# Layer one's late FFN weights: loading and high/low splitting in two batches, with scalar and gpsimd work reordered around them

A Trainium2 kernel in raw Bass, reviewed for correctness before it was run.

## The reference

~~~python
import numpy as np
import jax
import jax.numpy as jnp
def _softmax(x, axis=-1):
    return jax.nn.softmax(x, axis=axis)
def _gelu(x):
    return jax.nn.gelu(x, approximate=True)
def _silu(x):
    return jax.nn.silu(x)
def _sigmoid(x):
    return jax.nn.sigmoid(x)
def _layernorm(x, axis=-1, eps=1e-05):
    m = jnp.mean(x, axis=axis, keepdims=True)
    v = jnp.var(x, axis=axis, keepdims=True)
    return (x - m) / jnp.sqrt(v + eps)
def _scatter_add(tgt, idx, src, axis=0):
    return tgt.at[idx].add(src)
def _segment_sum(src, seg, n):
    return jax.ops.segment_sum(src, seg, n)
kernel_name = 'mk_prb_d2_jaxref_r8_2960ca'
def setup_inputs(seed: int=0):
    np.random.seed(seed)
    _w = jnp.asarray
    def _L0_attn_setup():
        import jax, jax.numpy as jnp
        import numpy as np
        BATCH, SEQ, HIDDEN = (2, 512, 512)
        HEADS, HEAD_DIM, BLOCK = (32, 128, 32)
        LAYER_IDX, N_LAYERS = (1, 32)
        EPS = 1e-05
        def _decays():
            base = 1.0 / 2.0 ** (8.0 / HEADS)
            exponent = jnp.arange(HEADS, dtype=jnp.float32) + 1.0
            factor = 1.0 - LAYER_IDX / (N_LAYERS - 1 + 1e-05) + 1e-05
            slope = (base ** exponent * factor)[:, None, None]
            r = jnp.arange(BLOCK, dtype=jnp.float32) + 1.0
            q_decay = jnp.exp(-slope * r[:, None])
            k_decay = jnp.exp(-slope * (BLOCK - r)[:, None])
            diff = r[:, None] - r[None, :]
            diag = slope[None] * diff[None, None]
            diag = jnp.where(diag >= 0, -diag, -jnp.inf)
            diag_decay = jnp.exp(diag)
            block_decay = jnp.exp(-slope * BLOCK)
            return (q_decay, k_decay, diag_decay, block_decay)
        key = jax.random.key(seed)
        ks = jax.random.split(key, 5)
        s = 0.02
        return {'hidden_states': jax.random.normal(ks[0], (BATCH, SEQ, HIDDEN), jnp.float32), 'qkv_w': jax.random.normal(ks[1], (3 * HEADS * HEAD_DIM, HIDDEN), jnp.float32) * s, 'out_w': jax.random.normal(ks[2], (HIDDEN, HEADS * HEAD_DIM), jnp.float32) * s, 'gate_w': jax.random.normal(ks[3], (HEADS * HEAD_DIM, HIDDEN), jnp.float32) * s, 'norm_w': jnp.ones((HEADS * HEAD_DIM,), jnp.float32)}
    _L0_attn_in = _L0_attn_setup()
    def _L0_ffn_setup():
        import jax, jax.numpy as jnp
        import numpy as np
        DIM = 512
        INTER = 128
        E = 16
        GROUPS = 4
        LIM = 2
        K = 2
        SHARED_INTER = 2 * INTER
        SCALE = 1.0
        key = jax.random.key(seed)
        ks = jax.random.split(key, 16)
        def n(k, shape, s=0.02):
            return jax.random.normal(k, shape, jnp.float32) * s
        return {'x': jax.random.normal(ks[0], (1, 256, DIM), jnp.float32), 'router_w': n(ks[1], (DIM, E)), 'router_b': n(ks[2], (E,)), 'router_bias': n(ks[3], (E,), 1.0), 'ew1': n(ks[4], (E, DIM, INTER)), 'eb1': n(ks[5], (E, INTER)), 'ew2': n(ks[6], (E, DIM, INTER)), 'eb2': n(ks[7], (E, INTER)), 'ew3': n(ks[8], (E, INTER, DIM)), 'eb3': n(ks[9], (E, DIM)), 'sw1': n(ks[10], (DIM, SHARED_INTER)), 'sb1': n(ks[11], (SHARED_INTER,)), 'sw2': n(ks[12], (DIM, SHARED_INTER)), 'sb2': n(ks[13], (SHARED_INTER,)), 'sw3': n(ks[14], (SHARED_INTER, DIM)), 'sb3': n(ks[15], (DIM,))}
    _L0_ffn_in = _L0_ffn_setup()
    def _L1_attn_setup():
        import jax, jax.numpy as jnp
        import numpy as np
        H = 512
        D = H // 4
        key = jax.random.key(seed)
        k1, k2, k3, k4, k5 = jax.random.split(key, 5)
        x = jax.random.normal(k1, (4, 512, H), dtype=jnp.float32)
        s_in = 1.0 / np.sqrt(H)
        Wqkv = jax.random.normal(k2, (H, 3 * D), dtype=jnp.float32) * s_in
        bqkv = jax.random.normal(k3, (3 * D,), dtype=jnp.float32) * 0.01
        Wo = jax.random.normal(k4, (D, H), dtype=jnp.float32) * (1.0 / np.sqrt(D))
        bo = jax.random.normal(k5, (H,), dtype=jnp.float32) * 0.01
        return {'x': x, 'Wqkv': Wqkv, 'bqkv': bqkv, 'Wo': Wo, 'bo': bo}
    _L1_attn_in = _L1_attn_setup()
    def _L1_ffn_setup():
        import jax, jax.numpy as jnp
        import numpy as np
        BATCH, SEQ, D = (2, 256, 512)
        K, TOPK, RANK = (64, 16, 16)
        ALPHA = 32.0
        SCALING = ALPHA / RANK
        key = jax.random.key(seed)
        k1, k2, k3, k4 = jax.random.split(key, 4)
        x = jax.random.normal(k1, (BATCH, SEQ, D), dtype=jnp.float32)
        A = jax.random.normal(k2, (K, RANK, D), dtype=jnp.float32) * 0.02
        B = jax.random.normal(k3, (K, D, RANK), dtype=jnp.float32) * 0.02
        Wr = jax.random.normal(k4, (K, D), dtype=jnp.float32) * 0.02
        return {'x': x, 'A': A, 'B': B, 'Wr': Wr}
    _L1_ffn_in = _L1_ffn_setup()
    _d = {'L0_attn_hidden_states': _L0_attn_in['hidden_states'], 'L0_attn_qkv_w': _L0_attn_in['qkv_w'], 'L0_attn_out_w': _L0_attn_in['out_w'], 'L0_attn_gate_w': _L0_attn_in['gate_w'], 'L0_attn_norm_w': _L0_attn_in['norm_w'], 'L0_ffn_router_w': _L0_ffn_in['router_w'], 'L0_ffn_router_b': _L0_ffn_in['router_b'], 'L0_ffn_router_bias': _L0_ffn_in['router_bias'], 'L0_ffn_ew1': _L0_ffn_in['ew1'], 'L0_ffn_eb1': _L0_ffn_in['eb1'], 'L0_ffn_ew2': _L0_ffn_in['ew2'], 'L0_ffn_eb2': _L0_ffn_in['eb2'], 'L0_ffn_ew3': _L0_ffn_in['ew3'], 'L0_ffn_eb3': _L0_ffn_in['eb3'], 'L0_ffn_sw1': _L0_ffn_in['sw1'], 'L0_ffn_sb1': _L0_ffn_in['sb1'], 'L0_ffn_sw2': _L0_ffn_in['sw2'], 'L0_ffn_sb2': _L0_ffn_in['sb2'], 'L0_ffn_sw3': _L0_ffn_in['sw3'], 'L0_ffn_sb3': _L0_ffn_in['sb3'], 'L1_attn_Wqkv': _L1_attn_in['Wqkv'], 'L1_attn_bqkv': _L1_attn_in['bqkv'], 'L1_attn_Wo': _L1_attn_in['Wo'], 'L1_attn_bo': _L1_attn_in['bo'], 'L1_ffn_A': _L1_ffn_in['A'], 'L1_ffn_B': _L1_ffn_in['B'], 'L1_ffn_Wr': _L1_ffn_in['Wr']}
    _x0 = _d['L0_attn_hidden_states']
    _d['L0_attn_hidden_states'] = jax.random.normal(jax.random.fold_in(jax.random.key(seed), 1), (8, 256, 512), dtype=_x0.dtype)
    del _x0
    return _d
def reference(L0_attn_hidden_states, L0_attn_qkv_w, L0_attn_out_w, L0_attn_gate_w, L0_attn_norm_w, L0_ffn_router_w, L0_ffn_router_b, L0_ffn_router_bias, L0_ffn_ew1, L0_ffn_eb1, L0_ffn_ew2, L0_ffn_eb2, L0_ffn_ew3, L0_ffn_eb3, L0_ffn_sw1, L0_ffn_sb1, L0_ffn_sw2, L0_ffn_sb2, L0_ffn_sw3, L0_ffn_sb3, L1_attn_Wqkv, L1_attn_bqkv, L1_attn_Wo, L1_attn_bo, L1_ffn_A, L1_ffn_B, L1_ffn_Wr):
    def _L0_attn_ref(hidden_states, qkv_w, out_w, gate_w, norm_w):
        import jax, jax.numpy as jnp
        import numpy as np
        BATCH, SEQ, HIDDEN = (2, 512, 512)
        HEADS, HEAD_DIM, BLOCK = (32, 128, 32)
        LAYER_IDX, N_LAYERS = (1, 32)
        EPS = 1e-05
        def _decays():
            base = 1.0 / 2.0 ** (8.0 / HEADS)
            exponent = jnp.arange(HEADS, dtype=jnp.float32) + 1.0
            factor = 1.0 - LAYER_IDX / (N_LAYERS - 1 + 1e-05) + 1e-05
            slope = (base ** exponent * factor)[:, None, None]
            r = jnp.arange(BLOCK, dtype=jnp.float32) + 1.0
            q_decay = jnp.exp(-slope * r[:, None])
            k_decay = jnp.exp(-slope * (BLOCK - r)[:, None])
            diff = r[:, None] - r[None, :]
            diag = slope[None] * diff[None, None]
            diag = jnp.where(diag >= 0, -diag, -jnp.inf)
            diag_decay = jnp.exp(diag)
            block_decay = jnp.exp(-slope * BLOCK)
            return (q_decay, k_decay, diag_decay, block_decay)
        b, s, _ = hidden_states.shape
        h, d, bs = (HEADS, HEAD_DIM, BLOCK)
        nb = s // bs
        q_decay, k_decay, diag_decay, block_decay = _decays()
        qkv = jax.nn.silu(hidden_states @ qkv_w.T)
        qkv = qkv.reshape(b, s, h, 3, d)
        q = jnp.moveaxis(qkv[:, :, :, 0], 2, 1)
        k = jnp.moveaxis(qkv[:, :, :, 1], 2, 1)
        v = jnp.moveaxis(qkv[:, :, :, 2], 2, 1)
        def to_blocks(x):
            return jnp.moveaxis(x.reshape(b, h, nb, bs, d), 2, 0)
        qb, kb, vb = (to_blocks(q), to_blocks(k), to_blocks(v))
        def step(kv, blk):
            cq, ck, cv = blk
            scores = jnp.einsum('bhnd,bhmd->bhnm', cq, ck) * diag_decay
            intra = jnp.einsum('bhnm,bhmd->bhnd', scores, cv)
            inter = jnp.einsum('bhnd,bhde->bhne', cq * q_decay, kv)
            kv_next = kv * block_decay + jnp.einsum('bhnd,bhne->bhde', ck * k_decay, cv)
            return (kv_next, intra + inter)
        kv0 = jnp.zeros((b, h, d, d), hidden_states.dtype)
        _, out_blocks = jax.lax.scan(step, kv0, (qb, kb, vb))
        attn = jnp.moveaxis(out_blocks, 0, 2)
        attn = attn.reshape(b, h, s, d).transpose(0, 2, 1, 3).reshape(b, s, h * d)
        xf = attn.astype(jnp.float32)
        xf = xf * jax.lax.rsqrt(jnp.mean(xf * xf, axis=-1, keepdims=True) + EPS)
        normed = norm_w * xf.astype(attn.dtype)
        gate = jax.nn.sigmoid(hidden_states @ gate_w.T)
        return gate * normed @ out_w.T
    def _L0_ffn_ref(x, router_w, router_b, router_bias, ew1, eb1, ew2, eb2, ew3, eb3, sw1, sb1, sw2, sb2, sw3, sb3):
        import jax, jax.numpy as jnp
        import numpy as np
        DIM = 512
        INTER = 128
        E = 16
        GROUPS = 4
        LIM = 2
        K = 2
        SHARED_INTER = 2 * INTER
        SCALE = 1.0
        shape = x.shape
        xt = x.reshape(-1, DIM)
        T = xt.shape[0]
        logits = xt @ router_w + router_b
        scores = jax.nn.softmax(logits.astype(jnp.float32), axis=-1) + router_bias
        g = scores.reshape(T, GROUPS, E // GROUPS)
        _, gidx = jax.lax.top_k(g.max(axis=-1), LIM)
        keep = jnp.zeros((T, GROUPS), bool).at[jnp.arange(T)[:, None], gidx].set(True)
        masked = jnp.where(keep[:, :, None], g, -jnp.inf).reshape(T, E)
        _, idx = jax.lax.top_k(masked, K)
        vals = (jnp.take_along_axis(scores, idx, axis=1) * SCALE).astype(x.dtype)
        gate = jnp.zeros((T, E), x.dtype).at[jnp.arange(T)[:, None], idx].add(vals)
        def step(y, p):
            w1, b1, w2, b2, w3, b3, ge = p
            h = jax.nn.silu(xt @ w1 + b1) * (xt @ w2 + b2)
            return (y + ge[:, None] * (h @ w3 + b3), None)
        y, _ = jax.lax.scan(step, jnp.zeros_like(xt), (ew1, eb1, ew2, eb2, ew3, eb3, gate.T))
        z = jax.nn.silu(xt @ sw1 + sb1) * (xt @ sw2 + sb2) @ sw3 + sb3
        return (y + z).reshape(shape)
    def _L1_attn_ref(x, Wqkv, bqkv, Wo, bo):
        import jax, jax.numpy as jnp
        import numpy as np
        H = 512
        D = H // 4
        B, S, C = x.shape
        d = C // 4
        qkv = jnp.einsum('bsc,cf->bsf', x, Wqkv) + bqkv
        qkv = qkv.reshape(B, S, 3, d)
        q, k, v = (qkv[:, :, 0], qkv[:, :, 1], qkv[:, :, 2])
        scale = 1.0 / jnp.sqrt(jnp.float32(d)).astype(x.dtype)
        attn = jnp.einsum('bqd,bkd->bqk', q, k) * scale
        attn = jax.nn.softmax(attn, axis=-1)
        out = jnp.einsum('bqk,bkd->bqd', attn, v)
        return jnp.einsum('bqd,dc->bqc', out, Wo) + bo
    def _L1_ffn_ref(x, A, B, Wr):
        import jax, jax.numpy as jnp
        import numpy as np
        BATCH, SEQ, D = (2, 256, 512)
        K, TOPK, RANK = (64, 16, 16)
        ALPHA = 32.0
        SCALING = ALPHA / RANK
        prefix = x.shape[:-1]
        xf = x.reshape(-1, x.shape[-1])
        N = xf.shape[0]
        scores = xf @ Wr.T
        top_vals, top_idx = jax.lax.top_k(scores, TOPK)
        gates = jax.nn.softmax(top_vals, axis=-1)
        G = jnp.zeros((N, K), xf.dtype).at[jnp.arange(N)[:, None], top_idx].set(gates)
        h = jnp.einsum('nd,krd->nkr', xf, A)
        out = jnp.einsum('nkr,kdr->nd', h * G[:, :, None], B)
        return (out * SCALING).reshape(*prefix, -1)
    x = L0_attn_hidden_states
    xn = _layernorm(x, axis=-1)
    x = x + _L0_attn_ref(xn, L0_attn_qkv_w, L0_attn_out_w, L0_attn_gate_w, L0_attn_norm_w) + _L0_ffn_ref(xn, L0_ffn_router_w, L0_ffn_router_b, L0_ffn_router_bias, L0_ffn_ew1, L0_ffn_eb1, L0_ffn_ew2, L0_ffn_eb2, L0_ffn_ew3, L0_ffn_eb3, L0_ffn_sw1, L0_ffn_sb1, L0_ffn_sw2, L0_ffn_sb2, L0_ffn_sw3, L0_ffn_sb3)
    xn = _layernorm(x, axis=-1)
    x = x + _L1_attn_ref(xn, L1_attn_Wqkv, L1_attn_bqkv, L1_attn_Wo, L1_attn_bo) + _L1_ffn_ref(xn, L1_ffn_A, L1_ffn_B, L1_ffn_Wr)
    return x
_drawn_inputs = setup_inputs
def setup_inputs(seed=0):
    import zlib
    import numpy as np
    out = dict(_drawn_inputs(seed))
    spreads = {'L0_attn_norm_w': (1.0, 0.2)}
    factors = {'L0_ffn_router_w': 8.0,
     'L0_ffn_router_b': 188.473,
     'L0_ffn_eb1': 8.0,
     'L0_ffn_eb2': 8.0,
     'L0_ffn_sb1': 34.896,
     'L0_ffn_sb2': 34.097,
     'L0_ffn_sb3': 2.806,
     'L1_attn_bqkv': 6.473,
     'L1_attn_bo': 7.254,
     'L1_ffn_A': 3.648,
     'L1_ffn_B': 3.499,
     'L1_ffn_Wr': 4.041}
    for name, (base, spread) in spreads.items():
        noise = np.random.default_rng([zlib.crc32(name.encode()), seed]).standard_normal(out[name].shape)
        drawn = base * np.exp(spread * noise) if base else spread * noise
        out[name] = jnp.asarray(drawn.astype(out[name].dtype))
    for name, factor in factors.items():
        out[name] = (out[name] * factor).astype(out[name].dtype)
    return out
~~~

## The kernel before

This version passed the check below.

Parts that the change does not touch are left out, as marked.

~~~python
import math
from contextlib import ExitStack
import numpy as np
import concourse.bass as bass
from concourse import mybir
F32 = mybir.dt.float32
F32R = mybir.dt.float32r
I32 = mybir.dt.int32
ALU = mybir.AluOpType
ACT = mybir.ActivationFunctionType
AX_X = mybir.AxisListType.X
P = 128
B, S, D = 8, 256, 512
T = B * S
NT = T // P
KC = D // P
GT = 512
NG = T // GT
TPG = GT // P
EPS = 1e-5
H, DH = 32, 128
NP_ = H // 2
SEC = KC * P
NSEC = 6
WCOLS = NSEC * SEC + 2 * SEC
OCOLS = 2 * D
MC = S + P
GROWS = 3 * 32
E, INTER, GROUPS = 16, 128, 4
K1, RANK = 64, 16
NR = K1 * RANK // P
NEG = -3.0e38
L_R = 3 * SEC
L_O = L_R + KC * K1
L_A = L_O + D
L_B = L_A + NR * SEC
L_USED = L_B + NR * D
SLOT_T = 256
CHOSEN = 2
NTILES = E + (CHOSEN * T - E) // SLOT_T
SLOTS = NTILES * SLOT_T
PIECE_A, PIECE = 2 * P, 192
PIECES_A = NR * SEC // PIECE_A
PIECES = PIECES_A + L_A // PIECE
L_ALL = L_USED
LATE_COLS = D
STEP = next(n for n in range(9, NTILES) if math.gcd(n, NTILES) == 1)
BACK = pow(STEP, -1, NTILES)
ROUND = 1.5 * 2.0 ** 23
NTHR = T // SLOT_T
C_TRI, C_ONES, C_EARLY, C_THR, C_TILE = 0, P, 2 * P, 2 * P + E * E, 2 * P + E * E + NTHR
C_ALL = C_TILE + NTILES
LINE, HOME = 1024, 256
def at_home(at):
    return at + (HOME - at) % LINE
class Chain:
    def __init__(self, eng, sem, n=0):
        self.eng, self.sem, self.n = eng, sem, n
    def link(self, ins):
        self.n += 1
        ins.then_inc(self.sem, 1)
        self.eng.wait_ge(self.sem, self.n)
def rsqrt(v, a_sem, n, chain, var, root, rstd):
    v.wait_ge(a_sem, n)
    chain.link(v.reciprocal(rstd, root))
    chain.link(v.tensor_tensor(rstd, rstd, var, ALU.mult))
    chain.link(v.tensor_tensor(root, root, rstd, ALU.add))
    chain.link(v.tensor_scalar(root, root, 0.5, None, ALU.mult))
    chain.link(v.reciprocal(rstd, root))
def three_passes(pe, out, parts, start, stop):
    n = len(parts)
    for i, (wh, wl, mh, ml) in enumerate(parts):
        pe.matmul(out, wh, mh, start=start and i == 0, stop=False, skip_group_check=True)
        pe.matmul(out, wh, ml, start=False, stop=False, skip_group_check=True)
        ins = pe.matmul(out, wl, mh, start=False, stop=stop and i == n - 1, skip_group_check=True)
    return ins
def two_layers(nc, x, w_pairs, o_pairs, decay, norm_w, router_w, router_rows, route_consts, token_ids, zeros, shared_w,
               shared_o, shared_b, ex, b3, l1_w, b_qkv, b_o, sel, ident_in, out):
    x_tiles = x.rearrange("b (s p) d -> (b s) p d", p=P)
    out_tiles = out.rearrange("b (s p) d -> (b s) p d", p=P)
    xn_dram = nc.dram_tensor("xn_rows", (T, D), F32, kind="Internal").ap()
    x1_dram = nc.dram_tensor("x1_rows", (HT, D), F32, kind="Internal").ap()
    token_slots = nc.dram_tensor("token_slots", (SLOTS, 1), I32, kind="Internal").ap()
    y_slots = nc.dram_tensor("y_slots", (SLOTS, D), F32, kind="Internal").ap()
    with ExitStack() as top:
        ident = top.enter_context(nc.sbuf_tensor("ident", [P, P], F32))
        slot_of = top.enter_context(nc.sbuf_tensor("slot_of", [P, CHOSEN, NT], I32))
        gate_of = top.enter_context(nc.sbuf_tensor("gate_of", [P, CHOSEN, NT], F32))
        expert_of = top.enter_context(nc.sbuf_tensor("expert_of", [P, NTILES], I32))
        token_at = top.enter_context(nc.sbuf_tensor("token_at", [P, SLOTS // P], I32))
        acc_at = -(-nc.sbuf_base // 32) * 32
        acc = top.enter_context(nc.sbuf_tensor("acc", [P, NT, D], F32))
        assert acc_at % LINE == HOME
        table_in = top.enter_context(nc.semaphore("token_table_in"))
        w1_at = at_home(nc.sbuf_top - 2 * 4 * L_ALL - LINE + 1)
        w1h, w1l = (nc.alloc_sbuf_tensor_at(f"l1_w{c}", [P, L_ALL], F32R, offset=w1_at + 4 * L_ALL * i)
                    for i, c in enumerate("hl"))
        w1_late = nc.alloc_sbuf_tensor_at("l1_w_late", [P, L_USED - L_B], F32, offset=w1_at + 4 * (L_ALL + L_B))
        experts_in = (ex, l1_w, xn_dram, y_slots, ident, expert_of, token_at, table_in, w1h, w1l)
        layer_one_in = (w1h, w1l, w1_late, l1_w, b_qkv, b_o, ident, acc, slot_of, gate_of, y_slots, out_tiles)
        with ExitStack() as ctx:
            attention(nc, ctx, x_tiles, xn_dram, x1_dram, token_slots, w_pairs, o_pairs, decay, norm_w, router_w,
# ... lines 103 to 256 left out
FACTORS = {1: (A11, B11), 2: (A12, B21), 3: (S4, B22), 4: (A22, T4), 5: (S1, T1), 6: (S2, T2), 7: (S3, T3)}
BANK = {1: 0, 2: 0, 5: 2, 3: 2, 6: 1, 7: 1, 4: 1}
ORDER = (1, 5, 6, 2, 7, 3, 4)
WBLK = 2 * P
WSEC = 7 * WBLK
RAW = 2 * SEC
HT = T // 2
HTILES = HT // P
UNITS = NP_
TOTAL = {"pe_p": 456, "pe_s": 128, "pe_av": 64, "pe_out": 136, "pe_sums": 1, "a_c": 388, "a_sq": 64,
# ... lines 267 to 270 left out
GROUP_OF = ((0, 0), (1, 0), (0, 2), (1, 2))
PIECE_N, SCORE_N = (1, 2, 5, 7), (3, 4, 6, 8)
class Round:
    SPLIT = {"front0": {"v": 2, "q": 6, "k": 10, "g": 14}, "front1": {"q": 4, "k": 8, "v": 10, "g": 14},
# ... lines 275 to 277 left out
    SUMMED = {"front0": {"q": 4, "k": 8, "g": 12}, "front1": {"q": 4, "k": 8, "g": 12}, "first": {"q": 4, "k": 8},
              "second": {"g": 4, "q": 8, "k": 12}, "even": {"g": 4, "v0": 8, "v1": 12, "q": 16, "k": 20},
              "odd": {"g": 4, "q": 8, "k": 12}}
    READY = {"second": (-4, 0, 6, 8), "even": (-4, 0, 6, 14), "odd": (-4, 0, 6), "end": (-4, 0)}
    PLACE = {"front0": {"q": 0, "k": 1, "g": 2, "v": 3}, "front1": {"q": 0, "k": 1, "g": 2, "v": 3},
# ... lines 283 to 317 left out
    def arrived(self, what):
        if self.even:
            return {"g": self.m * 2 + 1, "v0": self.m * 3 + 1, "v1": self.m * 3 + 2}.get(what, self.m * 2 + 2)
        if self.odd:
            return {"g": self.m * 3 + 2, "q": self.m * 3 + 3, "k": self.m * 2 + 3}[what]
# ... lines 323 to 325 left out
FRONT = [Round(f"front{h}") for h in range(2)]
FIRST, SECOND, END = (Round(k) for k in ("first", "second", "end"))
def zero(n):
    return isinstance(n, int) and n == 0
def attention(nc, ctx, x_tiles, xn_dram, x1_dram, token_slots, w_pairs, o_pairs, decay, norm_w, router_w,
# ... lines 331 to 333 left out
    def sb(name, shape, dt=F32):
        return ctx.enter_context(nc.sbuf_tensor(name, shape, dt))
    def sem(name):
        return ctx.enter_context(nc.semaphore(name))
# ... lines 338 to 407 left out
    def pair_section(p, j):
        cols = w_pairs[p]
        if j == 2:
            return cols[:, 0:NSEC * SEC].rearrange("q (t r c) -> q t r c", t=2, r=3)[:, :, 2, :]
        return cols[:, NSEC * SEC:WCOLS] if j == "v" else cols[:, 3 * j * SEC:(3 * j + 2) * SEC]
    def values_part(m, t, k):
        return w_pairs.rearrange("(m t) q c -> t m q c", t=2)[t][m][:, NSEC * SEC:WCOLS].rearrange("q (f k c) -> q f k c", f=2, k=2)[:, :, k, :]
# ... lines 415 to 513 left out
    with ExitStack() as inner:
        ps = [inner.enter_context(nc.psum_tensor(f"bank{i}", [P, GT], F32)) for i in range(8)]
# ... lines 516 to 541 left out
        dma_rows = [sem(f"dma_rows{g}") for g in range(2)]
        def bring(sp, r, what, src):
            place = r.place(what)
            to = w_in[:, place * WSEC:place * WSEC + RAW]
            if what == "g":
                to = to.rearrange("q (t c) -> q t c", t=2)
            sp.dma_start(to, src).then_inc(dma_w[place], 16)
        def bring_values(sp, r, k):
            place = r.place(f"v{k}")
# ... lines 551 to 554 left out
        def front():
# ... lines 556 to 602 left out
            def section_high(a, what, *pieces):
                for i in pieces:
                    if i == 0:
                        a.wait_ge(p_comb, FRONT[0].summed(what))
                    cols = piece(FRONT[0].place(what), i)
                    a.copy(wh[:, cols], w_in[:, cols]).then_inc(w_hi, 1)
            def vector(v):
                first[0].statistics(v, rows[0:TPG], arrived=s_x[0])
# ... lines 611 to 623 left out
            def gpsimd(pool):
                pool.memset(ones, 1.0)
                pool.wait_ge(ln_xn, 1)
                for i in range(2):
                    cols = piece(3, i)
                    pool.wait_ge(w_hi, i + 1)
                    pool.tensor_tensor(wl[:, cols], w_in[:, cols], wh[:, cols].bitcast(F32), ALU.subtract).then_inc(w_lo, 1)
                pool.wait_ge(dma_w[0], 16)
                add_up(pool, 0, p_comb, 0)
# ... lines 633 to 640 left out
                for j in range(2):
                    for i in range(4):
                        cols = piece(j, i)
                        pool.wait_ge(w_hi, FRONT[0].split("qk"[j]) - 3 + i)
                        pool.tensor_tensor(wl[:, cols], w_in[:, cols], wh[:, cols].bitcast(F32),
                                           ALU.subtract).then_inc(w_lo, 1)
            return {"sync": sync, "tensor": tensor, "scalar": scalar, "vector": vector, "gpsimd": gpsimd,
                    "section_high": section_high}
        def half(h):
            last = h == 1
            def wait(eng, sem_, n):
                eng.wait_ge(sem_, n + h * TOTAL.get(sem_.name, 0))
            if last:
                router = Routing(logits, rrows, consts, far[:, 4 * D:8 * D], small, sem)
# ... lines 655 to 680 left out
            V_ORDER = (0, 3, 2, 1)
# ... lines 682 to 803 left out
            def tensor(pe):
# ... lines 805 to 1070 left out
                if last:
                    square_sums()
                    pe.wait_ge(v_b3, 1)
                    pe.wait_ge(a_gt, NG)
                    pe.wait_ge(v_gt, NG)
                def shared_out(t):
                    if t == 0:
# ... lines 1078 to 1118 left out
            def scalar(a):
# ... lines 1120 to 1127 left out
                def take(r, j, what):
# ... lines 1129 to 1156 left out
                    else:
                        wait(a, pe_p, product_n(r, j, {"a": 2, "c": 3, "b": 4}[what]))
                    src = {"a": pj[0], "c": pj[2], "b": pj[1], "e": t5}[what]
                    if r.end:
                        a.activation(ysc[j]["ac".index(what)], src[:], ACT.Silu, bias=sbias[:, j:j + 1]).then_inc(a_c, 1)
                    else:
                        a.activation(dest(j, what), src[:], ACT.Tanh if j == 2 else ACT.Silu,
                                     scale=0.5 if j == 2 else 1.0).then_inc(a_c, 1)
                def take_v(r, i):
# ... lines 1166 to 1179 left out
                def split(r, what, *pieces):
                    for i in pieces:
                        cols = piece(r.place(what), i)
                        if i == 0 and what == "v":
                            wait(a, dma_w[3], 16 * r.arrived(what))
                        elif i == 0:
                            wait(a, p_comb, r.summed(what))
                        a.copy(wh[:, cols], w_in[:, cols]).then_inc(w_hi, 1)
                def split_o(n, i):
                    if i == 0:
# ... lines 1190 to 1424 left out
                for what in "qk":
                    for i in range(4):
                        cols = piece(FRONT[1].place(what), i)
                        if i == 0:
                            a.wait_ge(p_comb, TOTAL["p_comb"] + FRONT[1].summed(what))
                        a.copy(wh[:, cols], w_in[:, cols]).then_inc(w_hi, 1)
            def vector(v):
                (lead_rows, lead_weights), rest = experts["vector"](v) if last else ((None, None), None)
# ... lines 1433 to 1508 left out
                def shared_product(j, t):
                    if t:
                        wait(v, a_c, taken_n(END, "c", j))
                        wait(v, v_c, summed_n(END, j, "e"))
                        src = t5
                    else:
                        wait(v, pe_p, product_n(END, j, 4))
                        src = pj[1]
                    v.scalar_tensor_tensor(ysc[j][t], src[:], sbias[:, 2 + j:3 + j], ysc[j][t], ALU.add,
                                           ALU.mult).then_inc(v_sh, 1)
                def mean_square():
# ... lines 1520 to 1727 left out
            def gpsimd(pool):
# ... lines 1729 to 1732 left out
                def low(r, what, half=h):
                    pieces = 2 if what == "v" else 4
                    for i in range(pieces):
                        pool.wait_ge(w_hi, r.split(what) + (half * TOTAL["w_hi"] - pieces + i + 1))
                        cols = piece(r.place(what), i)
                        pool.tensor_tensor(wl[:, cols], w_in[:, cols], wh[:, cols].bitcast(F32), ALU.subtract).then_inc(
                            w_lo, 1)
                def add_low(r, what, half=h):
                    add(r, what, half)
                    low(r, what, half)
                def low_o(r, what="o"):
                    high, out, src = (soh, sol, so_in) if what == "so" else (oh, ol, o_in)
                    for i in range(2):
                        c = slice(i * GT, (i + 1) * GT)
                        wait(pool, w_hi, r.split(what) + (i - 1))
                        pool.tensor_tensor(out[:, c], src[:, c], high[:, c].bitcast(F32), ALU.subtract).then_inc(w_lo, 1)
                def add_squares(u, g):
                    wait(pool, a_sq, 4 * u + g + 1)
# ... lines 1751 to 1872 left out
        with nc.Block() as block:
# ... lines 1874 to 1890 left out
            def _(pool):
                for part in parts:
                    part["gpsimd"](pool)
def routed_experts(nc, new_sem, at, ps, ex, l1_w, xn_dram, y_slots, ident, expert_of, token_at, table_in, w1h, w1l,
                   blocks_end, blocks_used):
    end = at
# ... lines 1897 to 1961 left out
    def split_parts(i, a, b, a_first):
        if of_a(i, a_first):
            to = [w[:, L_A:L_B].rearrange("p (k r m) -> p k r m", k=KC, r=NR)[:, 2 * b:2 * b + 2, :, bass.ds(a * RANK, RANK)]
                  for w in (w1h, w1l)]
            return to, l1raw[b][:, 0:PIECE_A].rearrange("p (k m r) -> p k r m", k=2, r=NR)
        c = piece(i, a_first)
        return [w[:, c] for w in (w1h, w1l)], l1raw[b][:, 0:PIECE]
    def sync(sp):
        def expert(i):
# ... lines 1971 to 1989 left out
        def run(r, b, a_first=True):
# ... lines 1991 to 2001 left out
            elif is_tile:
                sp.wait_ge(a_y, i + 1)
                sp.wait_ge(v_y, i + 1)
                sp.dma_start(y_tiles[i], yb[n][:]).then_inc(dma_y[n], 16)
            is_piece, i, _, n = tile(r, b, 2, PIECES)
            if is_piece:
                load_piece(i, n, a_first)
# ... lines 2009 to 2057 left out
    def scalar(a):
        def run(r, b, a_first=True):
# ... lines 2060 to 2070 left out
            if is_tile:
# ... lines 2072 to 2074 left out
                for j in range(2):
                    a.copy(eh[n][:, w(j)], raw12[n][:, w(j)]).then_inc(a_hi, 1)
            is_piece, k, half_k, nk = tile(r, b, 0, PIECES)
            if is_piece:
                (high, _), raw = split_parts(k, half_k, nk, a_first)
# ... lines 2080 to 2123 left out
    def gpsimd(pool):
        def indices(i, n):
            pool.wait_ge(table_in, 1)
            pool.tensor_copy(cur[n][:], token_at[:, bass.ds(i * 2, 2)]).then_inc(p_cur, 1)
            pool.wait_ge(p_cur, i + 1)
        def gather(n):
            for s in range(2):
                pool.indirect_dma_start(xin[n][:, s, :], None, xn_dram,
                                        bass.IndirectOffsetOnAxis(ap=cur[n][:, s:s + 1], axis=0),
                                        bounds_check=T - 1, oob_is_err=False).then_inc(dma_x[n], 16)
        def lead():
# ... lines 2135 to 2138 left out
            for b in range(2):
                indices(b, b)
                gather(b)
        def run(r, b, a_first=True):
            is_tile, i, half, n = tile(r, b, 4)
            if is_tile:
                wait(pool, dma_x[n], half * 32)
                indices(i, n)
                pool.wait_ge(pe_xt, i * 2 - 2)
            is_piece, k, half_k, nk = tile(r, b, -1, PIECES)
            if is_piece:
                (high, low), raw = split_parts(k, half_k, nk, a_first)
                pool.wait_ge(a_l1, k + 1)
                pool.tensor_tensor(low, raw, high.bitcast(F32), ALU.subtract).then_inc(lo_l1, 1)
            if is_tile:
                gather(n)
            is_3, i3, _, n3 = tile(r, b, 1)
            if is_3:
# ... lines 2157 to 2162 left out
def layer_one(nc, new_sem, at, ps, w1h, w1l, w1_late, l1_w, b_qkv, b_o, ident, acc, slot_of, gate_of, y_slots, out_tiles,
# ... lines 2164 to 2170 left out
    def sem(name):
        return new_sem(name)
    wq, wr, wo, wb = ((w1h[:, a:b], w1l[:, a:b])
                          for a, b in ((0, L_R), (L_R, L_O), (L_O, L_A), (L_B, L_USED)))
    stage = sb("l1_stage", [P, TPG, D])
# ... lines 2176 to 2188 left out
    hf = sb("l1_hf", [P, GT])
    hh = [sb(f"l1_hh{i}", [P, GT], F32R) for i in range(2)]
    hl = [sb(f"l1_hl{i}", [P, GT], F32R) for i in range(2)]
    sr = sb("l1_sr", [P, TPG, K1])
    left = [sb(f"l1_left{i}", [P, TPG, K1]) for i in range(2)]
    top8 = sb("l1_top8", [P, 2, TPG, 8])
    bq = sb("l1_bq", [P, 3])
    nm = sb("l1_nm", [P, TPG])
    rz = sb("l1_rz", [P, TPG])
    stat = sb("l1_stat", [P, TPG, 6])
    mv = sb("l1_mv", [P, TPG, 2])
    var = sb("l1_var", [P, TPG])
    root = sb("l1_root", [P, TPG])
    rstd = sb("l1_rstd", [P, TPG])
    mx = sb("l1_mx", [P, TPG])
    sm = sb("l1_sum", [P, TPG])
    unused = sb("l1_unused", [P, 1])
    assert end <= at_home(nc.sbuf_top - 2 * 4 * L_ALL - LINE + 1)
    mb, hb, ob = ps[0:2], ps[2:4], ps[4:8]
    dma_c = sem("l1_dma_c")
    SCALE = float(np.float32(1.0) / np.sqrt(np.float32(DH)))
    names = ("pe_h", "pe_m", "pe_out", "a_qkv", "a_vt", "a_st", "a_exp", "a_rexp", "a_gh", "a_pt", "a_oh", "a_hh",
             "v_chain", "v_r", "v_nm", "v_max", "v_prob", "v_g", "v_ol", "v_hf", "v_hl", "v_fin",
             "v_var", "a_root", "v_xn", "a_xh", "v_xl", "p_bo", "v_comb", "dma_out")
    q = {n: sem(f"l1_{n}") for n in names}
    dma_y = [[sem(f"l1_dma_y{i}_{t}") for t in range(TPG)] for i in range(CHOSEN)]
    dma_bo = sem("l1_dma_bo")
    by_rank = [w[:, L_A:L_B].rearrange("p (k r m) -> p r k m", k=KC, r=NR) for w in (w1h, w1l)]
    by_gate = l1_w[:, L_B:L_USED].rearrange("(b r) (a d) -> r a b d", r=RANK, d=D)
    dma_late, a_late, lo_late = late
    late_cols = [(slice(L_B + k * LATE_COLS, L_B + (k + 1) * LATE_COLS), slice(k * LATE_COLS, (k + 1) * LATE_COLS))
                 for k in range(NR)]
    late_high = {("score", 0, 0): (0, 1, 2), ("scores_t", 0, 0): (3, 4, 5), ("score", 0, 1): (6, 7)}
    def rows_of(g, i, t):
        if i:
            return pt[t - 2][:] if t >= 2 else pr[:, 2 * t:2 * t + 2, :].rearrange("p a s -> p (a s)")
        return stage[:, t, :]
    events = []
    for g in range(NG + 1):
        mix = [[("hid", g - 1, j), ("mix", g - 1, j)] if g else [] for j in range(NR)]
        if g:
            mix[1] = mix[1][1:]
            mix[0] = mix[0][1:] if g == 1 else [("hid", g - 1, 1)] + mix[0][1:]
        if g == 0:
            events += [("rows", 0, 0), ("rows", 0, 1), ("stats", 0, 0), ("norm", 0, 0), ("rows", 0, 2), ("xt", 0, 0), ("xt", 0, 1)]
            events += [("rows", 0, 3), ("part", 0, 0), ("stats", 0, 1), ("part", 0, 1), ("part", 0, 2)]
            events += [("norm", 0, 1), ("xt", 0, 2), ("xt", 0, 3), ("score", 0, 0), ("part", 0, 3), ("part", 0, 4)]
            events += [("scores_t", 0, 0), ("part", 0, 5), ("route", 0, 0), ("vt", 0, 0), ("score", 0, 1), ("hid", 0, 0)]
            events += [("top", 0, 0), ("probs", 0, 0), ("probs", 0, 1), ("top", 0, 1), ("hid", 0, 1), ("top", 0, 2)]
            events += [("attend", 0, 0), ("gates", 0, 0)]
        elif g < NG:
            if g == 1:
                events += mix[0] + [("combine", g, 0)] + mix[1] + [("combine", g, 1)]
            else:
                events += [("combine", g, 0)] + mix[0] + [("combine", g, 1)] + mix[1]
            events += [("stats", g, 0)] + mix[2] + [("norm", g, 0)] + mix[3] + [("xt", g, 0), ("xt", g, 1)]
            events += mix[4] + [("xt", g, 2), ("xt", g, 3)] + mix[5]
            events += [("qkv", g, 2), ("qkv", g, 0), ("scores_t", g, 0), ("qkv", g, 1), ("route", g, 0), ("vt", g, 0)]
            events += [("score", g, 0), ("score", g, 1)] + mix[6] + [("top", g, 0)] + mix[7]
            events += [("probs", g, 0), ("probs", g, 1), ("hid", g, 0), ("top", g, 1), ("top", g, 2)]
            events += [("attend", g, 0), ("gates", g, 0)]
        else:
            events += sum(mix, [])
    quiet = ("combine", "rows", "stats", "norm", "top")
    QKV = (2, 0, 1)
    h_fill, h_taken, m_fill, m_taken = {}, [], {}, []
    for what, g, i in events:
        if what in ("qkv", "part", "hid"):
            h_fill[what, g, i] = len(h_taken)
            h_taken.append({"part": (q["a_qkv"], i + 1), "qkv": (q["a_qkv"], 3 * g + (i + 1) % 3 + 4),
                            "hid": (q["v_hf"], NR * g + i + 1)}[what])
        if what not in ("qkv", "part", "hid", "mix") and what not in quiet:
            m_fill[what, g, i] = len(m_taken)
            m_taken.append({"route": (q["v_r"], g + 1), "vt": (q["a_vt"], g + 1),
                            "score": (q["a_exp"], 2 * g + i + 1), "scores_t": (q["a_st"], g + 1), "gates": (q["a_gh"], g + 1),
                            "probs": (q["a_pt"], 2 * g + i + 1), "attend": (q["v_ol"], g + 1),
                            "xt": (q["v_xl"], KC * g + i + 1)}[what])
# ... lines 2266 to 2269 left out
    def tensor(pe):
# ... lines 2271 to 2275 left out
        def outputs(g, i):
            pe.wait_ge(q["v_hl"], NR * g + i + 1)
            if g == 0:
                pe.wait_ge(lo_late, PIECES + i + 1)
            c = slice(i * D, (i + 1) * D)
            for t in range(TPG):
                m = slice(t * P, (t + 1) * P)
                ins = three_passes(pe, ob[t][:], [(hh[i % 2][:, m], hl[i % 2][:, m], wb[0][:, c], wb[1][:, c])],
                                   False, i == NR - 1)
                if i == NR - 1:
                    ins.then_inc(q["pe_out"], 1)
        def attended(g, first, last):
# ... lines 2288 to 2293 left out
        for what, g, i in events:
# ... lines 2295 to 2327 left out
            if what == "mix":
                if i == 0:
                    attended(g, 0, TPG)
                else:
                    outputs(g, i - 1)
                if i == NR - 1:
                    outputs(g, i)
                continue
            bank = fill(mb, m_fill, m_taken, (what, g, i))
            if what == "scores_t":
                parts = [(wr[0][:, k * K1:(k + 1) * K1], wr[1][:, k * K1:(k + 1) * K1], xh[g % 2][:, k, :],
                          xl[g % 2][:, k, :]) for k in range(KC)]
# ... lines 2340 to 2351 left out
                    ins = pe.transpose(bank[:, t * P:(t + 1) * P], stage[:, tile, k * P:(k + 1) * P], ident[:])
            elif what == "vt":
                pe.wait_ge(q["a_qkv"], 3 * g + 4 if g else 6)
                for t in range(TPG):
                    ins = pe.transpose(bank[:, t * P:(t + 1) * P], qkv[:, 2, t * P:(t + 1) * P], ident[:])
            elif what == "score":
                if g == i == 0:
                    pe.wait_ge(q["a_qkv"], 2)
                elif i == 0:
                    pe.wait_ge(q["a_qkv"], 3 * g + 6)
                for t in range(2):
                    ins = pe.matmul(bank[:, t * S:(t + 1) * S], qkv[:, 0, i * S + t * P:i * S + (t + 1) * P],
                                    qkv[:, 1, i * S:(i + 1) * S], start=True, stop=True)
            elif what == "gates":
                pe.wait_ge(q["v_g"], g + 1)
                for t in range(TPG):
                    ins = pe.transpose(bank[:, t * P:(t + 1) * P], gg[:, t, :, :].rearrange("p k c -> p (k c)"),
                                       ident[:])
            elif what == "probs":
                pe.wait_ge(q["v_prob"], 2 * g + i + 1)
                for kt in range(2):
                    for t in range(2):
                        ins = pe.transpose(bank[:, kt * S + t * P:kt * S + (t + 1) * P],
                                           pr[:, 2 * i + t, kt * P:(kt + 1) * P], ident[:])
            elif what == "attend":
                pe.wait_ge(q["a_pt"], 2 * g + 2)
                for b in range(2):
                    for kt in range(2):
                        ins = pe.matmul(bank[:, b * S:(b + 1) * S], vt[:, 2 * b + kt, :],
                                        pt[b][:, kt * S:(kt + 1) * S], start=kt == 0, stop=kt == 1)
            ins.then_inc(q["pe_m"], 1)
    def scalar(a):
        for what, g, i in events:
            for k in late_high.get((what, g, i), ()):
                cols, src = late_cols[k]
                if k == 0:
                    a.wait_ge(dma_late, 16 * ((PIECES + 1) // 2 + 2 * NR))
                a.copy(w1h[:, cols], w1_late[:, src]).then_inc(a_late, 1)
            if what == ("norm" if g else "stats"):
                n = g + 2 if g else i + 1
                t2 = slice(0, TPG) if g else slice(2 * i, 2 * i + 2)
                a.wait_ge(q["v_var"], n)
                a.activation(root[:, t2], var[:, t2], ACT.Sqrt).then_inc(q["a_root"], 1)
                if n == 2:
                    a.activation(unused[:], ident[:, 0:1], ACT.Exp)
            if (what, i) == ("top", 0):
                a.wait_ge(q["v_nm"], g + 1)
                for t in range(TPG):
                    ins = a.activation(gates[:, t, :], sr[:, t, :], ACT.Exp, bias=nm[:, t:t + 1])
                ins.then_inc(q["a_rexp"], 1)
            if what in quiet or what in ("route", "hid"):
                continue
            if what == "part":
                n = h_fill[what, g, i]
                if i == 0:
                    a.wait_ge(dma_c, 16)
                a.wait_ge(q["pe_h"], n + 1)
                a.activation(qkv[:, i % 3, i // 3 * S:(i // 3 + 1) * S], hb[n % 2][:, 0:S], ACT.Identity,
                             bias=bq[:, i % 3:i % 3 + 1]).then_inc(q["a_qkv"], 1)
                continue
            if what == "qkv":
                n = h_fill[what, g, i]
                a.wait_ge(q["pe_h"], n + 1)
                if g:
                    a.wait_ge(q["pe_m"], m_fill["attend", g - 1, 0] + 1)
                a.activation(qkv[:, i, :], hb[n % 2][:], ACT.Identity, bias=bq[:, i:i + 1]).then_inc(q["a_qkv"], 1)
                continue
            if what == "mix":
                a.wait_ge(q["v_hf"], NR * g + i + 1)
                a.copy(hh[i % 2][:], hf[:]).then_inc(q["a_hh"], 1)
                continue
            n = m_fill[what, g, i]
            bank = mb[n % 2]
            if what == "score":
                a.wait_ge(q["v_max"], 2 * g + i + 1)
                for t in range(2):
                    ins = a.activation(pr[:, 2 * i + t, :], bank[:, t * S:(t + 1) * S], ACT.Exp,
                                       bias=mx[:, 2 * i + t:2 * i + t + 1], scale=SCALE,
                                       accum_out=sm[:, 2 * i + t:2 * i + t + 1])
                ins.then_inc(q["a_exp"], 1)
                continue
            a.wait_ge(q["pe_m"], n + 1)
            if what == "xt":
                a.copy(*x_part(xh, g, i, bank)).then_inc(q["a_xh"], 1)
            elif what == "scores_t":
                a.copy(st, bank[0:K1, :]).then_inc(q["a_st"], 1)
            elif what == "vt":
                a.copy(vt[:].rearrange("p t d -> p (t d)"), bank[:]).then_inc(q["a_vt"], 1)
            elif what == "gates":
                if g:
                    a.wait_ge(q["v_hf"], NR * g)
                a.copy(gt[:], bank[:]).then_inc(q["a_gh"], 1)
            elif what == "probs":
                a.copy(pt[i][:], bank[:]).then_inc(q["a_pt"], 1)
            elif what == "attend":
                a.copy(oh[:], bank[:]).then_inc(q["a_oh"], 1)
    def vector(v):
        c = Chain(v, q["v_chain"])
        for what, g, i in events:
            if what in ("vt", "qkv", "part", "hid", "probs", "scores_t", "gates"):
                continue
            if what == "rows":
                for choice in range(CHOSEN):
# ... lines 2455 to 2540 left out
            if what == "mix":
                h = h_fill["hid", g, i]
                v.wait_ge(q["pe_h"], h + 1)
                if i == 0:
                    v.wait_ge(q["a_gh"], g + 1)
                if NR * g + i:
                    v.wait_ge(q["v_hl"], NR * g + i)
                v.tensor_tensor(hf[:], hb[h % 2][:], gt[:], ALU.mult).then_inc(q["v_hf"], 1)
                v.wait_ge(q["a_hh"], NR * g + i + 1)
                v.tensor_tensor(hl[i % 2][:], hf[:], hh[i % 2][:].bitcast(F32),
                                ALU.subtract).then_inc(q["v_hl"], 1)
                if i == NR - 1:
                    for t in range(TPG):
                        tile = acc[:, g * TPG + t, :]
# ... lines 2555 to 2560 left out
            if what == "route":
                v.wait_ge(q["pe_m"], n + 1)
                v.tensor_copy(sr[:].rearrange("p t k -> p (t k)"), bank[:, 0:TPG * K1]).then_inc(q["v_r"], 1)
                v.wait_ge(q["v_r"], g + 1)
            elif what == "score":
                v.wait_ge(q["pe_m"], n + 1)
                t2 = slice(2 * i, 2 * i + 2)
# ... lines 2568 to 2572 left out
                    ins = v.tensor_scalar(pr[:, 2 * i + t, :], pr[:, 2 * i + t, :], sm[:, 2 * i + t:2 * i + t + 1],
                                          None, ALU.mult)
                ins.then_inc(q["v_prob"], 1)
            elif what == "xt":
                v.wait_ge(q["a_xh"], KC * g + i + 1)
                high, left_in = x_part(xh, g, i, bank)
                v.tensor_tensor(x_part(xl, g, i, bank)[0], left_in, high.bitcast(F32), ALU.subtract).then_inc(q["v_xl"], 1)
            elif what == "attend":
                v.wait_ge(q["a_oh"], g + 1)
                v.tensor_tensor(ol[:], bank[:], oh[:].bitcast(F32), ALU.subtract).then_inc(q["v_ol"], 1)
    def gpsimd(pool):
        def gather(g, i, tiles=range(TPG)):
            if g and i:
                pool.wait_ge(q["pe_m"], m_fill["attend", g - 1, 0] + 1)
            elif g:
                pool.wait_ge(q["pe_m"], m_fill["xt", g - 1, KC - 1] + 1)
            for t in tiles:
                tt = g * TPG + t
                pool.indirect_dma_start(
                    rows_of(g, i, t), None, y_slots,
                    bass.IndirectOffsetOnAxis(ap=slot_of[:, i, tt:tt + 1], axis=0)).then_inc(dma_y[i][t], 16)
        def late_low(*ks):
            for k in ks:
                cols, src = late_cols[k]
                pool.wait_ge(a_late, PIECES + k + 1)
                pool.tensor_tensor(w1l[:, cols], w1_late[:, src], w1h[:, cols].bitcast(F32),
                                   ALU.subtract).then_inc(lo_late, 1)
        for done, n in stored:
            pool.wait_ge(done, n)
        for t in range(TPG):
            for i in range(CHOSEN):
                gather(0, i, [t])
        late_low(0, 1, 2, 3)
        gather(1, 0)
        pool.wait_ge(dma_bo, 16)
        for g in range(NG):
            if g == 0:
                late_low(4, 5, 6, 7)
                gather(1, 1)
            for t in range(g * TPG, (g + 1) * TPG):
                if t % TPG == 0:
                    pool.wait_ge(q["v_xn"], g + 2)
                pool.tensor_tensor(acc[:, t, :], acc[:, t, :], bo[:], ALU.add).then_inc(q["p_bo"], 1)
            if 0 < g < NG - 1:
                gather(g + 1, 0)
                gather(g + 1, 1)
    def sync(sp):
        sp.dma_start(bq[:], b_qkv).then_inc(dma_c, 16)
        sp.wait_ge(dma_y[1][TPG - 1], 16)
        for k in range(NR):
            for j in range(2):
                to = w1_late[j:P:2, k * D:(k + 1) * D]
                sp.dma_start(to, by_gate[NR * j + k]).then_inc(dma_late, 16)
        sp.wait_ge(q["v_xn"], 2)
        sp.dma_start(bo[:], b_o.partition_broadcast(P)).then_inc(dma_bo, 16)
        for t in range(NT):
            sp.wait_ge(q["v_fin"], t + 1)
            sp.dma_start(out_tiles[t], acc[:, t, :]).then_inc(q["dma_out"], 16)
        sp.wait_ge(q["dma_out"], 16 * NT)
    return {"sync": sync, "tensor": tensor, "scalar": scalar, "vector": vector, "gpsimd": gpsimd}
def decay_tables():
    slope = (1.0 / 2.0 ** (8.0 / H)) ** (np.arange(H) + 1.0) * (1.0 - 1.0 / (31 + 1e-5) + 1e-5)
    n_m = np.arange(S)[None, :] - np.arange(P)[:, None]
    d = np.where(n_m >= 0, np.exp(-slope[:, None, None] * np.maximum(n_m, 0)), 0.0).astype(np.float32)
    d = np.concatenate([d, d[:, :, :P]], 2)
    return np.ascontiguousarray(d.reshape(NP_, 2, P, MC).transpose(0, 2, 1, 3))
def route_consts():
    def rows(x):
        return np.broadcast_to(np.asarray(x, np.float32), (P, len(x)))
    return np.concatenate([
        np.triu(np.ones((P, P), np.float32), 1), np.ones((P, P), np.float32),
        rows(np.tril(np.ones((E, E)), -1).reshape(E * E)), rows(np.arange(NTHR) * SLOT_T),
        rows(np.arange(NTILES))], 1)
def chunks(w):
    return w.reshape(KC, P, -1).transpose(1, 0, 2)
def layouts(a):
    qkv = a["L0_attn_qkv_w"].reshape(H, 3, DH, KC, P).transpose(0, 1, 4, 3, 2)
    gate = a["L0_attn_gate_w"].reshape(H, DH, KC, P).transpose(0, 3, 2, 1)
    sections = [w[h::2].reshape(NP_, P, SEC) for h in range(2) for w in (qkv[:, 0], qkv[:, 1], gate)]
    v = np.stack([qkv[0::2, 2], qkv[1::2, 2]], 3).reshape(NP_, P, 2 * SEC)
    def first(w):
        return w.reshape(-1, KC, P, INTER).transpose(0, 2, 1, 3).reshape(-1, P, SEC)
    biases = [a[f"L0_ffn_eb{i}"][:, :, None] for i in (1, 2)]
    ex = np.concatenate([first(a["L0_ffn_ew1"]), first(a["L0_ffn_ew2"])] + biases + [a["L0_ffn_ew3"]], 2)
    halves = [a[n].reshape(KC, P, 2, INTER).transpose(2, 1, 0, 3).reshape(2, P, SEC) for n in ("L0_ffn_sw1", "L0_ffn_sw2")]
    wqkv = a["L1_attn_Wqkv"].reshape(KC, P, 3, DH).transpose(1, 2, 0, 3).reshape(P, 3 * SEC)
    wa = a["L1_ffn_A"].reshape(NR, P, KC, P).transpose(3, 0, 2, 1).reshape(P, NR * SEC)
    wb = a["L1_ffn_B"].transpose(0, 2, 1).reshape(NR, P, D).transpose(1, 0, 2).reshape(P, NR * D)
    return {
        "x": a["L0_attn_hidden_states"],
# ... lines 2663 to 2683 left out
def kernel(**inputs):
# ... lines 2685 to 2688 left out
    for name, a in layouts({k: np.asarray(v) for k, v in inputs.items()}).items():
        a = np.ascontiguousarray(a)
        arrays[f"in_{name}_dram"] = a
        aps[name] = nc.dram_tensor(f"in_{name}_dram", a.shape, mybir.dt.from_np(a.dtype), kind="ExternalInput").ap()
    aps["out"] = nc.dram_tensor("out_dram", (B, S, D), F32, kind="ExternalOutput").ap()
# ... lines 2694 to 2696 left out
~~~

## The change

The last section of layer one's weights (`L_B:L_USED`, the FFN's B matrix) was loaded only after the first row gathers, then split into high and low parts in the middle of group 0's work. The change starts the first `EARLY = 4` column blocks as soon as the sync engine leaves the expert phase, and splits them before group 0 begins. The other four blocks still load after the gathers. They are split between the `mix` steps, which takes copies off the scalar engine's busy stretch and lets gpsimd add the output bias and gather group 1 sooner.

~~~diff
--- before.py
+++ after.py
@@ -42,9 +42,9 @@
 PIECE_A, PIECE = 2 * P, 192
 PIECES_A = NR * SEC // PIECE_A
 PIECES = PIECES_A + L_A // PIECE
 L_ALL = L_USED
-LATE_COLS = D
+LATE_COLS, EARLY = D, 4
 STEP = next(n for n in range(9, NTILES) if math.gcd(n, NTILES) == 1)
 BACK = pow(STEP, -1, NTILES)
 ROUND = 1.5 * 2.0 ** 23
 NTHR = T // SLOT_T
@@ -2217,9 +2217,8 @@
     by_gate = l1_w[:, L_B:L_USED].rearrange("(b r) (a d) -> r a b d", r=RANK, d=D)
     dma_late, a_late, lo_late = late
     late_cols = [(slice(L_B + k * LATE_COLS, L_B + (k + 1) * LATE_COLS), slice(k * LATE_COLS, (k + 1) * LATE_COLS))
                  for k in range(NR)]
-    late_high = {("score", 0, 0): (0, 1, 2), ("scores_t", 0, 0): (3, 4, 5), ("score", 0, 1): (6, 7)}
     def rows_of(g, i, t):
         if i:
             return pt[t - 2][:] if t >= 2 else pr[:, 2 * t:2 * t + 2, :].rearrange("p a s -> p (a s)")
         return stage[:, t, :]
@@ -2380,14 +2379,16 @@
                         ins = pe.matmul(bank[:, b * S:(b + 1) * S], vt[:, 2 * b + kt, :],
                                         pt[b][:, kt * S:(kt + 1) * S], start=kt == 0, stop=kt == 1)
             ins.then_inc(q["pe_m"], 1)
     def scalar(a):
+        def late_high(k):
+            cols, src = late_cols[k]
+            if k in (0, EARLY):
+                a.wait_ge(dma_late, 16 * ((PIECES + 1) // 2 + 2 * (NR if k else EARLY)))
+            a.copy(w1h[:, cols], w1_late[:, src]).then_inc(a_late, 1)
+        for k in range(EARLY):
+            late_high(k)
         for what, g, i in events:
-            for k in late_high.get((what, g, i), ()):
-                cols, src = late_cols[k]
-                if k == 0:
-                    a.wait_ge(dma_late, 16 * ((PIECES + 1) // 2 + 2 * NR))
-                a.copy(w1h[:, cols], w1_late[:, src]).then_inc(a_late, 1)
             if what == ("norm" if g else "stats"):
                 n = g + 2 if g else i + 1
                 t2 = slice(0, TPG) if g else slice(2 * i, 2 * i + 2)
                 a.wait_ge(q["v_var"], n)
@@ -2418,8 +2419,10 @@
                 continue
             if what == "mix":
                 a.wait_ge(q["v_hf"], NR * g + i + 1)
                 a.copy(hh[i % 2][:], hf[:]).then_inc(q["a_hh"], 1)
+                if g == 0 and EARLY + i < NR:
+                    late_high(EARLY + i)
                 continue
             n = m_fill[what, g, i]
             bank = mb[n % 2]
             if what == "score":
@@ -2601,26 +2604,27 @@
             pool.wait_ge(done, n)
         for t in range(TPG):
             for i in range(CHOSEN):
                 gather(0, i, [t])
-        late_low(0, 1, 2, 3)
+        late_low(*range(EARLY))
         gather(1, 0)
         pool.wait_ge(dma_bo, 16)
         for g in range(NG):
-            if g == 0:
-                late_low(4, 5, 6, 7)
-                gather(1, 1)
             for t in range(g * TPG, (g + 1) * TPG):
                 if t % TPG == 0:
                     pool.wait_ge(q["v_xn"], g + 2)
                 pool.tensor_tensor(acc[:, t, :], acc[:, t, :], bo[:], ALU.add).then_inc(q["p_bo"], 1)
             if 0 < g < NG - 1:
                 gather(g + 1, 0)
+            if g < NG - 1:
                 gather(g + 1, 1)
+            if g == 0:
+                late_low(*range(EARLY, NR))
     def sync(sp):
         sp.dma_start(bq[:], b_qkv).then_inc(dma_c, 16)
-        sp.wait_ge(dma_y[1][TPG - 1], 16)
         for k in range(NR):
+            if k == EARLY:
+                sp.wait_ge(dma_y[1][TPG - 1], 16)
             for j in range(2):
                 to = w1_late[j:P:2, k * D:(k + 1) * D]
                 sp.dma_start(to, by_gate[NR * j + k]).then_inc(dma_late, 16)
         sp.wait_ge(q["v_xn"], 2)
~~~

## The check

The check is the build for the chip, then a run in the instruction-level simulator with its race detector on. The run must end, and the outputs must be finite and agree with the reference within bounds. The ways it can end:

A. it passes
B. a data race: two accesses to the same memory (SBUF, PSUM or DRAM) that nothing orders, a PSUM bank conflict among them
C. a semaphore race: a wait that different increments can meet, or an increment or clear that is not ordered with a wait and can change what the wait sees
D. deadlock or hang: instructions wait on each other for ever, whether the build finds the cycle, the simulator stops, or the run times out
E. NaN or inf turns up in an output or on the way
F. wrong values: finite, but they differ from the reference by more than the check allows
G. a read of memory that was never written or still holds another tile's data, or an access out of bounds
H. the build refuses the kernel: no space, an operand or instruction that the hardware rules do not allow, or a check of the builder such as low-precision accumulation
I. the chip stops the program with an error

## The review, before the run

**Constants.** `NR = 8`, `L_B = 6400`, `L_USED = 10496`, `PIECES = 16 + 12 = 28`, `(PIECES + 1) // 2 = 14`. `dma_late` therefore stands at 224 when the expert phase's pieces are in.

**Semaphore `dma_late` (least trust).** The sync engine issues eight DMAs for k = 0..3, then `sp.wait_ge(dma_y[1][TPG - 1], 16)`, then eight more for k = 4..7. All sixteen use `.then_inc(dma_late, 16)`.
- Scalar now waits twice: for 16·(14+8) = 352 before k = 0, and for 16·(14+16) = 480 before k = 4.
- The second wait asks for everything issued and is sound. The first asks for a part.
- For 352 to mean "k = 0..3 have landed", the second batch must not be issued until the first has landed or scalar has passed its wait. The only gate is `dma_y[1][3]`, the gather of group 0's last second-choice rows. Gpsimd issues that gather after the `stored` waits and before `late_low(*range(EARLY))`, so it depends on neither `dma_late` nor `a_late`.
- Increments from DMAs 8..15 can therefore replace missing ones from DMAs 0..7. Sharing the sync queue does not help: the Trainium skill's DMA page says that completion is not FIFO per issuing engine, and that two in-flight DMAs sharing a semaphore can satisfy a partial wait early.
- The same page says a hardware-generated DMA on k < 16 engines posts the other 16−k increments at once. If the slowest dimensions are 64 and 8 here, k is 8. Sixteen issued DMAs then add 128 at once, and 224 + 128 = 352 with no data landed.
- The old code had one wait, for 480. In the neighbouring code `dma_y` has one semaphore per choice and row tile of a group, and `dma_out` is only awaited in full.

**`w1_late` memory.** It aliases `w1l[:, L_B:]`, and `late_low` subtracts in place. The early loads no longer follow the `stored` waits. The sync engine has already passed `a_y` and `v_y` for every expert tile, so expert compute is over; only y stores may be in flight. A race would need `yb` to lie in that tail or in the tail of `w1h`. The expert allocation is not shown, so some risk of B remains.

**Last expert pieces on the same semaphore.** Scalar's wait for piece 26 precedes the `a_y` increments that the sync engine waits for. The new early DMAs should not disturb it.

**`a_late` and `lo_late` counts.** Scalar still produces k = 0..7 in order: four before the events, four after `mix` 0..3 of group 0. Gpsimd waits for `PIECES + k + 1`, and tensor waits for `lo_late` at `PIECES + i + 1`. Counts match over all eight.

**Deadlock.**
- Scalar's opening wait needs only sync DMAs that precede the gather wait.
- Its wait for k = 4 needs group 0's gathers, which gpsimd issues first.
- `outputs(0, 4)` needs `late_low(4)`, which needs scalar's `mix` 0 copy and gpsimd past `gather(1, 1)`. That gather waits for group 0's `attend`, which comes before the mixes.
- `gather(1, 1)` precedes `late_low(4..7)`, so `combine(1, 1)` is not held by it. No cycle found.

**Gathers.** For g = 0 the loop now issues only `gather(1, 1)`; `gather(1, 0)` came earlier. For g = 1 and 2 both run as before. Each group is gathered once, and the reuse waits on `pr`, `pt` and `stage` are unchanged.

**Bias adds.** They moved ahead of `late_low(4..7)` but keep `v_xn >= g + 2` and `dma_bo`. Safe.

**Numerics, shapes, PSUM.** Same slices, dtypes and operations; no bank is touched by the change.

The partial wait on a semaphore shared by two unordered DMA batches is a concrete fault. A happens-before detector should report it even if the simulated timing happens to be kind.

Chances: A 16%, B 11%, C 67%, D 2%, E 1%, F 1%, G 1%, H 1%, I 0%.

Forecast: C

## The result

The version failed with a semaphore race.

~~~text
SemaphoreRace: SP (I-1232) increments semaphore 192:e_dma_l10 from 352 to 368 and is not ordered after Activation (I-11272)'s wait for it >= 352, which can be met by SP (I-1223) (incremented it to 240), SP (I-1224) (incremented it to 256), SP (I-1225) (incremented it to 272), SP (I-1226) (incremented it to 288), SP (I-1227) (incremented it to 304), SP (I-1228) (incremented it to 320), SP (I-1229) (incremented it to 336), SP (I-1230) (incremented it to 352) and also by SP (I-1224) (incremented it to 256), SP (I-1225) (incremented it to 272), SP (I-1226) (incremented it to 288), SP (I-1227) (incremented it to 304), SP (I-1228) (incremented it to 320), SP (I-1229) (incremented it to 336), SP (I-1230) (incremented it to 352) and this update: on hardware the wait may pass after either.
~~~

## The repair

A later version passed the same check. Against the failing version:

~~~diff
--- before.py
+++ after.py
@@ -2210,18 +2210,19 @@
     names = ("pe_h", "pe_m", "pe_out", "a_qkv", "a_vt", "a_st", "a_exp", "a_rexp", "a_gh", "a_pt", "a_oh", "a_hh",
              "v_chain", "v_r", "v_nm", "v_max", "v_prob", "v_g", "v_ol", "v_hf", "v_hl", "v_fin",
              "v_var", "a_root", "v_xn", "a_xh", "v_xl", "p_bo", "v_comb", "dma_out")
     q = {n: sem(f"l1_{n}") for n in names}
     dma_y = [[sem(f"l1_dma_y{i}_{t}") for t in range(TPG)] for i in range(CHOSEN)]
     dma_bo = sem("l1_dma_bo")
     by_rank = [w[:, L_A:L_B].rearrange("p (k r m) -> p r k m", k=KC, r=NR) for w in (w1h, w1l)]
     by_gate = l1_w[:, L_B:L_USED].rearrange("(b r) (a d) -> r a b d", r=RANK, d=D)
     dma_late, a_late, lo_late = late
+    dma_rest = sem("l1_dma_rest")
     late_cols = [(slice(L_B + k * LATE_COLS, L_B + (k + 1) * LATE_COLS), slice(k * LATE_COLS, (k + 1) * LATE_COLS))
                  for k in range(NR)]
     def rows_of(g, i, t):
         if i:
             return pt[t - 2][:] if t >= 2 else pr[:, 2 * t:2 * t + 2, :].rearrange("p a s -> p (a s)")
         return stage[:, t, :]
     events = []
     for g in range(NG + 1):
         mix = [[("hid", g - 1, j), ("mix", g - 1, j)] if g else [] for j in range(NR)]
@@ -2376,20 +2377,22 @@
                 pe.wait_ge(q["a_pt"], 2 * g + 2)
                 for b in range(2):
                     for kt in range(2):
                         ins = pe.matmul(bank[:, b * S:(b + 1) * S], vt[:, 2 * b + kt, :],
                                         pt[b][:, kt * S:(kt + 1) * S], start=kt == 0, stop=kt == 1)
             ins.then_inc(q["pe_m"], 1)
     def scalar(a):
         def late_high(k):
             cols, src = late_cols[k]
-            if k in (0, EARLY):
-                a.wait_ge(dma_late, 16 * ((PIECES + 1) // 2 + 2 * (NR if k else EARLY)))
+            if k == 0:
+                a.wait_ge(dma_late, 16 * ((PIECES + 1) // 2 + 2 * EARLY))
+            if k == EARLY:
+                a.wait_ge(dma_rest, 32 * (NR - EARLY))
             a.copy(w1h[:, cols], w1_late[:, src]).then_inc(a_late, 1)
         for k in range(EARLY):
             late_high(k)
         for what, g, i in events:
             if what == ("norm" if g else "stats"):
                 n = g + 2 if g else i + 1
                 t2 = slice(0, TPG) if g else slice(2 * i, 2 * i + 2)
                 a.wait_ge(q["v_var"], n)
                 a.activation(root[:, t2], var[:, t2], ACT.Sqrt).then_inc(q["a_root"], 1)
@@ -2620,19 +2623,19 @@
             if g == 0:
                 late_low(*range(EARLY, NR))
     def sync(sp):
         sp.dma_start(bq[:], b_qkv).then_inc(dma_c, 16)
         for k in range(NR):
             if k == EARLY:
                 sp.wait_ge(dma_y[1][TPG - 1], 16)
             for j in range(2):
                 to = w1_late[j:P:2, k * D:(k + 1) * D]
-                sp.dma_start(to, by_gate[NR * j + k]).then_inc(dma_late, 16)
+                sp.dma_start(to, by_gate[NR * j + k]).then_inc(dma_late if k < EARLY else dma_rest, 16)
         sp.wait_ge(q["v_xn"], 2)
         sp.dma_start(bo[:], b_o.partition_broadcast(P)).then_inc(dma_bo, 16)
         for t in range(NT):
             sp.wait_ge(q["v_fin"], t + 1)
             sp.dma_start(out_tiles[t], acc[:, t, :]).then_inc(q["dma_out"], 16)
         sp.wait_ge(q["dma_out"], 16 * NT)
     return {"sync": sync, "tensor": tensor, "scalar": scalar, "vector": vector, "gpsimd": gpsimd}
 def decay_tables():
     slope = (1.0 / 2.0 ** (8.0 / H)) ** (np.arange(H) + 1.0) * (1.0 - 1.0 / (31 + 1e-5) + 1e-5)
~~~

## Which parts matter

Each of these was run through the same check:

- only the part of the repair at lines 2219 to 2219 (from `late_cols = [(slice(L_B + k * LATE_COLS, L_B + (k + 1) * LATE_COLS), s`) of the failing version: failed with a semaphore race, as before
- the repair without its part at lines 2385 to 2386 (from `if k in (0, EARLY):`) of the failing version: deadlocked ("DeadlockException: Deadlock detected! / simulate(): machine quiescent with 26 timeline(s) still parked — deadlock: /   core 0 I-11328: parked on SemWait { wait: SyncWait { sync_type: semaphore, id: 192, ant_name: Some("e_dma_l10"), wait_mode: sem_ge_imm, wait_value: Some(480), wait_reg: None }, receive_overhead_ns: 8 }")
- the repair without its part at lines 2629 to 2629 (from `sp.dma_start(to, by_gate[NR * j + k]).then_inc(dma_late, 16)`) of the failing version: failed with a semaphore race, as before

## Why

**The fault.** The change made scalar wait for part of what `dma_late` receives, while the sync engine went on to issue the rest without knowing that the wait had passed.

The sync engine issues two DMAs per k, each ending in `.then_inc(dma_late, 16)`. Within that loop it stops only at `if k == EARLY: sp.wait_ge(dma_y[1][TPG - 1], 16)`. Scalar opens layer one with `a.wait_ge(dma_late, 16 * ((PIECES + 1) // 2 + 2 * (NR if k else EARLY)))`, which for k = 0 is 16·(14 + 8) = 352.

**The arithmetic of the message.**
- The expert phase's pieces leave the semaphore at 16·14 = 224.
- I-1223 to I-1230 take it from 224 to 352 in eight steps, so they are the DMAs of k = 0..3.
- I-1232 takes it from 352 to 368, so it is the ninth DMA: k = 4, j = 0.

The message gives two sets that can satisfy 352. One is all eight early DMAs. The other is seven of them plus I-1232, with I-1223, the first half of k = 0, missing. After the second set scalar would copy `w1_late` columns that may not have arrived.

**Why the gate does not help.** `dma_y[1][TPG - 1]` is raised by a gpsimd gather. Gpsimd issues that gather before `late_low(*range(EARLY))`, which is the first place in layer one's printed code where it waits on `a_late`, scalar's signal after the wait. So nothing leads from scalar's wait to the ninth DMA. The earlier version awaited only the full 480 for these sixteen DMAs, so no subset could meet it.

**The repair.** Three places act together.
- `dma_rest = sem("l1_dma_rest")` creates a second semaphore. Alone it changes nothing: that run failed with the race as before.
- `.then_inc(dma_late if k < EARLY else dma_rest, 16)` takes the late DMAs off `dma_late`. This removes the race, because 352 becomes the highest value `dma_late` can reach, and every DMA counted on it must have finished. Without this line the race came back.
- `a.wait_ge(dma_rest, 32 * (NR - EARLY))` moves the second wait. It asks for 128, which is all eight late DMAs at 16 each.

Without that last part the run deadlocked. Scalar's wait for 480 comes in code order inside `late_high(EARLY)`, after the first `mix` copy of group 0. The sync engine's first eight DMAs raise `dma_late` to 352, and its other eight raise `dma_rest`. Scalar therefore waits for 480 on a semaphore that no remaining instruction increments. This fits the printed `wait_value: Some(480)` on `e_dma_l10`. The other parked timelines are not printed.

This is a cure and does not merely silence the check: each of the two waits now needs every DMA counted on its semaphore.

**What has nothing to do with it.** The repaired version keeps the early loads, the copies placed after `mix`, the reordered bias adds and gathers, and `EARLY = 4`, and it passes. Early loading was not itself wrong; sharing the count was.

**Not settled.** The failing run gives no output values. Making the sync engine wait for `dma_late` at 352 before k = 4 should also order the two batches, at the price of a stall (not run).

## On a chip

Yes, it could do harm: scalar could pass its wait with early columns still in flight and split bytes that are not yet the weights, and nothing in the printed code would report it. This rests on the Trainium skill's page "DMA: Bandwidth & Descriptors", which says that completion is not FIFO per issuing engine and reports stale reads on trn2 when two DMAs in flight shared one semaphore. No chip run of this kernel is shown, and how often the timing would allow it is unknown.

## The review in hindsight

The review was right in both cause and letter. The deciding step was to ask what the first wait's number means: "The second wait asks for everything issued and is sound. The first asks for a part."

It then followed the only gate back to its source and found that the gather "depends on neither `dma_late` nor `a_late`". That closed the one way in which the code might have ordered the batches. The 224 and 352 it worked out agree with the values in the tool message.

Its calculation that sixteen issued DMAs might reach 352 with no data landed was stated as conditional on k = 8, and no run tests it. The message needs less: one late increment standing in for one early one. The count, deadlock and gather checks agree with the repaired version, which keeps those parts and passes. No real flaw is visible.

## What to carry to other kernels

When one batch of DMAs is split in two so that a consumer can start early, check every wait below the semaphore's final count. If a later DMA on the same semaphore can be issued before that wait is known to have passed and before the earlier DMAs are known to have landed, the wait does not say which data has landed. Give each batch its own semaphore and wait for that batch's full count, as the Trainium skill's DMA page advises for buffers in flight. Move the increments and the waits together: here moving only the increments deadlocked, and moving only the wait left the race.
